# A change to a kernel

A Trainium2 kernel in raw Bass. Each change is traced through the code before it is run; then its result is given, and at the end why.

## The inputs

The reference program's inputs, by name, type and shape:

~~~text
x: float32 [32, 128, 128]
ctx_768: float32 [32, 128, 96]
L0_xattn_ln1_g: float32 [128]
L0_xattn_ln1_b: float32 [128]
L0_xattn_Wq1: float32 [128, 1024]
L0_xattn_Wk1: float32 [128, 1024]
L0_xattn_Wv1: float32 [128, 1024]
L0_xattn_Wo1: float32 [1024, 128]
L0_xattn_bo1: float32 [128]
L0_xattn_ln2_g: float32 [128]
L0_xattn_ln2_b: float32 [128]
L0_xattn_Wq2: float32 [128, 1024]
L0_xattn_Wk2: float32 [96, 1024]
L0_xattn_Wv2: float32 [96, 1024]
L0_xattn_Wo2: float32 [1024, 128]
L0_xattn_bo2: float32 [128]
L0_xattn_ln3_g: float32 [128]
L0_xattn_ln3_b: float32 [128]
L0_xattn_Wp: float32 [128, 1024]
L0_xattn_bp: float32 [1024]
L0_xattn_Wf2: float32 [512, 128]
L0_xattn_bf2: float32 [128]
L1_xattn_Wq: float32 [128, 128]
L1_xattn_bq: float32 [128]
L1_xattn_Wk: float32 [96, 128]
L1_xattn_bk: float32 [128]
L1_xattn_Wv: float32 [96, 128]
L1_xattn_bv: float32 [128]
L1_xattn_Wo: float32 [128, 128]
L1_xattn_bo: float32 [128]
L1_xattn_ln_g: float32 [128]
L1_xattn_ln_b: float32 [128]
L1_xattn_W1: float32 [128, 512]
L1_xattn_b1: float32 [512]
L1_xattn_W2: float32 [512, 128]
L1_xattn_b2: float32 [128]
L2_xattn_Wq: float32 [128, 1024]
L2_xattn_Wk: float32 [96, 1024]
L2_xattn_Wv: float32 [96, 1024]
L2_xattn_Wo: float32 [1024, 128]
L2_xattn_bo: float32 [128]
L2_xattn_gamma: float32 [128]
L2_xattn_beta: float32 [128]
L3_xattn_Wq: float32 [128, 128]
L3_xattn_Wk: float32 [128, 96]
L3_xattn_Wv: float32 [128, 96]
L3_xattn_Wo: float32 [128, 128]
L3_xattn_bo: float32 [128]
~~~

## The kernel

This version passes the check below. Parts that the changes do not touch are left out, as marked.

~~~python
from contextlib import ExitStack
from dataclasses import dataclass
import concourse.bass as bass
from concourse import mybir
FP32 = mybir.dt.float32
ALU = mybir.AluOpType
ACT = mybir.ActivationFunctionType
AX = mybir.AxisListType
BATCHES, TOKENS, DIM = 32, 128, 128
CTX = 96
HEADS = 16
WIDE = 64
NARROW = DIM // HEADS
INNER = HEADS * WIDE
EPS = 1e-5
FF_HIDDEN = 4 * DIM
# ... lines 17 to 22 stand in the diff
    def plus(self, k):
        return At(self.n + k, self.i)
    def times(self, per, k=0):
        if self.i is None:
            return per * self.n + k
        return self.i * per + (per * self.n + k)
    @property
    def index(self):
        return self.times(1)
class Ring:
    BANKS = 4
    def __init__(self, order, steps, batches, other_orders):
        self.batches = batches
        self.nth, self.fill, self.at_fill = {}, {}, []
        seen = {"act": 0, "dve": 0}
        self.per_step = dict.fromkeys(seen, 0)
        for _, _, engine in order:
            self.per_step[engine] += 1
        self.engine = {name: engine for name, _, engine in order}
        for step in steps:
            for name, lag, engine in other_orders.get(step, order):
                if 0 <= step + lag < batches:
                    seen[engine] += 1
                    self.nth[name, step + lag] = seen[engine]
                    self.fill[name, step + lag] = len(self.at_fill)
                    self.at_fill.append((engine, seen[engine]))
    def count(self, name, at):
        base = self.nth[name, at.n]
        return base if at.i is None else at.i * self.per_step[self.engine[name]] + base
    def bank(self, name, at):
        return self.fill[name, at.n] % self.BANKS
    def before(self, name, at):
        n = self.fill[name, at.n] - self.BANKS
        if n < 0:
            return None
        engine, base = self.at_fill[n]
        return engine, (base if at.i is None else at.i * self.per_step[engine] + base)
def pipeline(engine, step, first, last, steady_first, steady_last, before_loop=lambda: None):
    count = (steady_last - steady_first + 1) // 2 * 2
# ... lines 62 to 70 left out
def keep_clock(nc, to, ident, count):
    for _ in range(count):
        nc.tensor.matmul(to, ident[:, :], ident[:, :], start=True, stop=True)
def build(nc, a, out):
    ctx = ExitStack()
    with ctx:
        def sb(name, shape):
            return ctx.enter_context(nc.sbuf_tensor(name, shape, FP32))
        def sem(name):
            return ctx.enter_context(nc.semaphore(name))
        x = sb("x", [TOKENS, BATCHES, DIM])
        ctxT = sb("ctxT", [CTX + 1, BATCHES, TOKENS])
        ident = sb("ident", [128, 128])
        ones_row = CTX
        W = {}
# ... lines 86 to 94 left out
        bq = sb("bq", [128, 1])
        head_mask = sb("head_mask", [128, SLOT_HEADS])
        quad_mask = sb("quad_mask", [128, 4])
# ... lines 98 to 103 left out
        norm = {n: (sb(f"{n}_g", [DIM, 1]), sb(f"{n}_b", [DIM, 1])) for n in ("ln1", "ln2", "ln3", "L1_ln", "L2_ln")}
        bias = {n: sb(f"bias_{n}", [128, DIM]) for n in ("L0a", "L0b", "L0ff", "L1", "L1ff", "L2", "L3")}
        minus_half = sb("minus_half", [128, 1])
        eps = sb("eps", [128, 1])
# ... lines 108 to 114 left out
        loaded = {g: sem(f"loaded_{g}") for g in groups}
        stored = sem("stored")
        loads = dict.fromkeys(loaded, 0)
        def load(queue, group, dst, src):
            loads[group] += 16
            queue.dma_start(dst, src).then_inc(loaded[group], 16)
# ... lines 121 to 133 left out
        with nc.Block() as block:
            @block.sync
            def _(sp):
                load(sp, "x_early", x[:, 0:early, :], x_dram[:, 0:early, :])
                load_norm(sp, "ln1", "ln1", "L0_xattn_ln1_g", "L0_xattn_ln1_b")
                for w in ("q", "k"):
                    load(sp, "L0a_qk", W["L0a", w][:, :], a[f"L0_xattn_W{w}1"])
            @block.gpsimd
            def _(pool):
                nc.gpsimd.memset(ident[:, :], 0.0).then_inc(consts_ready, 1)
                pool.wait_ge(consts_ready, 1)
                nc.gpsimd.affine_select(out=ident[:, :], in_=ident[:, :], compare_op=ALU.not_equal, fill=1.0,
                                        base=0, pattern=[[-1, 128]], channel_multiplier=1).then_inc(consts_ready, 1)
                nc.gpsimd.memset(minus_half[:, :], -0.5).then_inc(consts_ready, 1)
                nc.gpsimd.memset(eps[:, :], EPS).then_inc(consts_ready, 1)
                pool.wait_ge(consts_ready, 4)
        def later_loads(sp):
# ... lines 151 to 155 left out
            for w in ("q", "k", "v", "o"):
                src = a[f"L3_xattn_W{w}"]
# ... lines 158 to 182 left out
        with nc.sbuf_tensor("ctx_rows", [TOKENS, BATCHES, CTX], FP32) as ctx_rows:
            with nc.allow_non_contiguous_dma(reason="a few hundred bias elements, once"):
                attention(nc, "L0a", x, x, None, W["L0a", "q"], W["L0a", "k"], W["L0a", "v"], W["L0a", "o"],
                          ident, minus_half, eps, bias["L0a"], norm["ln1"], head=WIDE, kv_rows=DIM,
                          scale=WIDE ** -0.5, waits=[(loaded["x_early"], 16), (loaded["ln1"], 16 * 2)],
                          tensor_waits=[(loaded["L0a_qk"], 16 * 2)],
                          late_weights=(loaded["L0a"], L0A_LATE), late_x=(loaded["x"], X_LATE),
                          sync_program=later_loads)
            with ExitStack() as work:
                banks = work.enter_context(nc.psum_tensor("setup_banks", [128, 8, BANK], FP32))
                block = work.enter_context(nc.Block())
                @block.gpsimd
                def _(pool):
                    nc.gpsimd.memset(ctxT[ones_row:ones_row + 1, :, :], 1.0).then_inc(mask_ready, 1)
                    pool.wait_ge(mask_ready, 1)
                    nc.gpsimd.memset(head_mask[:, :], 1.0).then_inc(mask_ready, 1)
                    steps = 2
                    for lo in (0, 64):
                        for base, sign in ((0, 1), (NARROW - 1, -1)):
                            pool.wait_ge(mask_ready, steps)
                            part = head_mask[lo:lo + 64, :]
# ... lines 204 to 207 left out
                    pool.wait_ge(mask_ready, steps)
                    nc.gpsimd.tensor_tensor(quad_mask[:, :], head_mask[:, 0:4], head_mask[:, 4:8],
                                            ALU.add).then_inc(mask_ready, 1)
                    pool.wait_ge(mask_ready, steps + 1)
                @block.tensor
                def _(pe):
                    pe.wait_ge(loaded["ctx"], 16)
                    for n in range(BATCHES // 4):
                        if n >= 4:
                            pe.wait_ge(ctx_bank_copied["act" if n % 2 else "dve"], (n - 4) // 2 + 1)
                        for k in range(4):
                            last = nc.tensor.transpose(banks[0:CTX, 4 + n % 4, 128 * k:128 * k + 128],
                                                       ctx_rows[:, 4 * n + k, :], ident[:, :])
                        last.then_inc(ctx_bank_full, 1)
                    pe.wait_ge(loaded["L3"], 16 * 5)
                    for n, (w, cols) in enumerate((("q", DIM), ("k", CTX), ("v", CTX), ("o", DIM))):
                        nc.tensor.transpose(banks[0:cols, n, 0:DIM], W["L3", w][:, 0:cols],
                                            ident[:, :]).then_inc(w3_bank_full, 1)
                def copy_ctx(n):
                    return (ctxT[0:CTX, 4 * n:4 * n + 4, :],
                            banks[0:CTX, 4 + n % 4, :].rearrange("p (b t) -> p b t", b=4))
                @block.vector
                def _(dve):
                    for n in range(0, BATCHES // 4, 2):
                        dve.wait_ge(ctx_bank_full, n + 1)
                        nc.vector.tensor_copy(*copy_ctx(n)).then_inc(ctx_bank_copied["dve"], 1)
                    for n, (w, rows) in enumerate((("q", DIM), ("k", CTX), ("v", CTX), ("o", DIM))):
                        dve.wait_ge(w3_bank_full, n + 1)
                        nc.vector.tensor_copy(W["L3", w + "T"][0:rows, :], banks[0:rows, n, 0:DIM])
                @block.scalar
                def _(act):
                    for n in range(1, BATCHES // 4, 2):
                        act.wait_ge(ctx_bank_full, n + 1)
                        nc.scalar.activation(*copy_ctx(n), ACT.Copy).then_inc(ctx_bank_copied["act"], 1)
        attention(nc, "L0b", x, x, ctxT, W["L0b", "q"], W["L0b", "k"], W["L0b", "v"], W["L0b", "o"],
                  ident, minus_half, eps, bias["L0b"], norm["ln2"], head=WIDE, kv_rows=CTX, scale=WIDE ** -0.5,
                  waits=[(loaded["L0b"], loads["L0b"])])
# ... lines 245 to 253 stand in the diff
                     kv_rows=CTX, norm=norm["L2_ln"], out_scale=WIDE ** -0.5)
        narrow = Layer("L3", W["L3", "qT"], W["L3", "kT"], W["L3", "vT"], W["L3", "oT"], bias["L3"],
                       scale=NARROW ** -0.5, kv_rows=CTX)
        wide_and_narrow(nc, wide, narrow, x, ctxT, ident, minus_half, eps, quad_mask,
                        [(loaded["L2"], loads["L2"]), (loaded["L3"], loads["L3"])], (out_dram, stored))
def attention(nc, layer, x, dst, ctxT, wq, wk, wv, wo, ident, minus_half, eps, bias_o, norm, *, head, kv_rows,
              scale, waits, tensor_waits=None, q_bias=None, head_mask=None, out_scale=1.0, late_weights=None,
              late_x=None, sync_program=None, store=None):
    wide = head == WIDE
    residual = dst is x
    self_attention = ctxT is None
    if wide:
        order = [("q0", 2, "act"), ("k0", 2, "act"), ("Wo", -1, "dve"), ("T0", 0, "act"), ("T1", 0, "act"),
                 ("q1", 2, "act"), ("k1", 2, "act"), ("T2", 0, "act"), ("T3", 0, "act"),
                 ("v0", 1, "dve"), ("v1", 1, "dve"), ("hT", 3, "dve"), ("PV0", 0, "dve"), ("PV1", 0, "dve")]
    else:
        order = [("PV0", -1, "dve"), ("hT", 3, "dve"), ("qk", 2, "act"), ("T0", 0, "act"), ("T1", 0, "act"),
                 ("Wo", -1, "dve"), ("T2", 0, "act"), ("T3", 0, "act"), ("v0", 1, "act"), ("iT", 0, "act")]
    first, last = -4, BATCHES
    steady_first, steady_last = 3, BATCHES - 5
    if wide:
        other_orders = {}
    else:
        other_orders = {t: [order[2], order[1]] + order[3:] for t in (-1, 0)}
    ring = Ring(order, range(first, last + 1), BATCHES, other_orders)
    chunks = INNER // 128
    half_rows = 64
# ... lines 281 to 283 left out
    GROUP = 4
    QUAD = DIM // 4
    SKEW = QUAD + NARROW
    def here(at, lag):
        return 0 <= at.n + lag < BATCHES
    with ExitStack() as ctx:
        def sb(name, shape):
            return ctx.enter_context(nc.sbuf_tensor(f"{layer}_{name}", shape, FP32))
        def sem(name):
            return ctx.enter_context(nc.semaphore(f"{layer}_{name}"))
        rows_h = sb("rows_h", [TOKENS, DIM])
        hT = sb("hT", [DIM, 2, TOKENS])
        cT = None if self_attention else sb("cT", [kv_rows, 2, TOKENS])
        if wide:
            qT = sb("qT", [128, 2, chunks, TOKENS])
            kT = sb("kT", [128, 2, chunks, TOKENS])
            v = sb("v", [TOKENS, 2, INNER])
            oT = sb("oT", [128, chunks, TOKENS])
        else:
            qT = sb("qT", [128, 2, TOKENS])
            kT = sb("kT", [128, 2, TOKENS])
            k_apart = sb("k_apart", [128, 2, SLOT_HEADS, TOKENS])
            v = sb("v", [TOKENS, 2, 4, 4 * SKEW])
            oT = sb("oT", [128, 1, TOKENS])
            inv_wide = sb("inv_wide", [TOKENS, 2, HEADS, NARROW])
            invT = sb("invT", [128, TOKENS])
        probs = sb("probs", [TOKENS, PROBS_0 + PROBS_1, SLOT_HEADS, TOKENS])
        probsT = sb("probsT", [TOKENS, HEADS, TOKENS])
# ... lines 312 to 314 left out
        table_loader = sb("table_loader", [TOKENS, 1])
# ... lines 316 to 318 left out
        row_max = sb("row_max", [TOKENS, 2, SLOT_HEADS])
        neg_max = sb("neg_max", [TOKENS, SLOT_HEADS])
        sums = sb("sums", [TOKENS, 2, 2, GROUP])
        inv_sum = sb("inv_sum", [TOKENS, 2, 2, GROUP])
        scores = ctx.enter_context(nc.psum_tensor(f"{layer}_scores", [TOKENS, 2, 2, GROUP, TOKENS], FP32))
        ring_banks = ctx.enter_context(nc.psum_tensor(f"{layer}_ring", [128, Ring.BANKS, BANK], FP32))
        filled = {"act": sem("ring_filled_act"), "dve": sem("ring_filled_dve")}
        emptied = {"act": sem("ring_emptied_act"), "dve": sem("ring_emptied_dve")}
# ... lines 327 to 329 left out
        rows_h_ready = sem("rows_h_ready")
        if not self_attention:
            cT_ready = sem("cT_ready")
        if residual:
            x_bias_ready = sem("x_bias_ready")
        scores_full = [sem("scores_full_0"), sem("scores_full_1")]
        max_ready = [sem("max_ready_0"), sem("max_ready_1")]
        neg_max_ready = sem("neg_max_ready")
        shifted = sem("shifted")
        exp_ready = [sem("exp_ready_0"), sem("exp_ready_1")]
        sum_ready = sem("sum_ready")
        inverted = [sem("inverted_0"), sem("inverted_1")]
        if wide:
            divided = sem("divided")
        else:
            v_cleared = sem("v_cleared")
            keys_apart = sem("keys_apart")
            inv_wide_ready = sem("inv_wide_ready")
        block = ctx.enter_context(nc.Block())
        def slot_probs(at, s):
            return probs[:, PROBS_0 + at.n % PROBS_1 if s == 1 else at.n % PROBS_0, :, :]
        def bank(name, at):
            return ring_banks[:, ring.bank(name, at), :]
        def await_filled(engine, name, at):
            engine.wait_ge(filled[ring.engine[name]], ring.count(name, at))
        def await_emptied(engine, name, at):
            engine.wait_ge(emptied[ring.engine[name]], ring.count(name, at))
        def steps(engine, step):
            def before_loop():
                if late_x:
                    engine.wait_ge(*late_x)
            pipeline(engine, step, first, last, steady_first, steady_last, before_loop)
# ... lines 362 to 364 left out
        def _(pe):
            idle_bank = scores[:, 0, 0, 0, :]
            keep_clock(nc, idle_bank, ident, START_COUNT)
            for semaphore, value in tensor_waits or waits:
                pe.wait_ge(semaphore, value)
            def start_fill(name, at):
                before = ring.before(name, at)
                if before:
                    pe.wait_ge(emptied[before[0]], before[1])
                return bank(name, at)
            def filled_by(instruction, name):
                instruction.then_inc(filled[ring.engine[name]], 1)
            def score(at, s):
                p = at.n % 2
                if wide:
                    await_emptied(pe, f"q{s}", at)
                    await_emptied(pe, f"k{s}", at)
                else:
                    pe.wait_ge(keys_apart, at.times(1, 1))
                if at.n >= 1 and s == 1:
                    pe.wait_ge(shifted, at.times(1, 0))
                for i in range(GROUP if wide else 1):
                    for r in range(2):
                        if at.n >= 1 and s == 0 and i == 0:
                            pe.wait_ge(exp_ready[0], at.times(2, r - 1))
# ... lines 390 to 434 left out
            def values(at, n):
                if late_weights and at.n == 0 and n == 0:
                    pe.wait_ge(*late_weights)
                to = start_fill(f"v{n}", at)
                cols = BANK if wide else DIM
                filled_by(nc.tensor.matmul(to[:, 0:cols], kv_source(at), wv[0:kv_rows, cols * n:cols * (n + 1)],
                                           start=True, stop=True), f"v{n}")
# ... lines 442 to 470 left out
            def transpose_h(at):
                pe.wait_ge(rows_h_ready, at.times(1, 1))
                filled_by(nc.tensor.transpose(start_fill("hT", at)[:, 0:TOKENS], rows_h[:, :], ident[:, :]), "hT")
# ... lines 474 to 540 left out
            def copied(to, src):
                nc.scalar.activation(to, src, ACT.Copy).then_inc(emptied["act"], 1)
# ... lines 543 to 572 left out
            def values(at):
                if at.n == 0:
                    act.wait_ge(v_cleared, 1)
                await_filled(act, "v0", at)
                copied(v[:, at.n % 2, :, :].rearrange("p g (j k) -> p g j k", k=SKEW)[:, :, :, 0:NARROW],
                       bank("v0", at)[:, 0:DIM].rearrange("p (g j d) -> p g j d", j=4, d=NARROW))
            def turned_probs(at, n):
                await_filled(act, f"T{n}", at)
                copied(probsT[:, GROUP * n:GROUP * (n + 1), :].rearrange("p h t -> p (h t)"), bank(f"T{n}", at))
# ... lines 582 to 619 left out
        def _(dve):
# ... lines 621 to 638 left out
            def row_maxima(at, s):
                dve.wait_ge(scores_full[s], at.times(1, 1))
                nc.vector.tensor_reduce(row_max[:, s, :], slot(s), AX.X, ALU.max).then_inc(max_ready[s], 1)
                dve.wait_ge(max_ready[s], at.times(1, 1))
            def negate_maxima(at):
                if at.n >= 1:
                    dve.wait_ge(exp_ready[0], at.times(2, 0))
                nc.vector.tensor_scalar(neg_max[:, :], row_max[:, 0, :], -scale, None,
                                        ALU.mult).then_inc(neg_max_ready, 1)
            def subtract_maxima(at):
                if not wide and at.n >= 1:
                    await_filled(dve, "T3", at.plus(-1))
                nc.vector.tensor_tensor(slot_probs(at, 1), slot(1),
                                        row_max[:, 1, :].unsqueeze(2).to_broadcast([TOKENS, SLOT_HEADS, TOKENS]),
                                        ALU.subtract).then_inc(shifted, 1)
# ... lines 654 to 675 left out
            def weighted_wide(at, s):
                await_filled(dve, f"PV{s}", at)
                nc.vector.tensor_copy(oT[:, GROUP * s:GROUP * (s + 1), :].rearrange("p c t -> p (c t)"),
                                      bank(f"PV{s}", at)).then_inc(emptied["dve"], 1)
            def weighted_narrow(at):
                await_emptied(dve, "iT", at)
                await_filled(dve, "PV0", at)
                nc.vector.tensor_tensor(oT[:, 0, :], bank("PV0", at)[:, 0:TOKENS], invT[:, :],
                                        ALU.mult).then_inc(emptied["dve"], 1)
            def turned_h(at):
                await_filled(dve, "hT", at)
                src = bank("hT", at)[:, 0:TOKENS]
                if norm is None:
                    nc.vector.tensor_copy(hT[:, at.n % 2, :], src).then_inc(emptied["dve"], 1)
                else:
                    nc.vector.tensor_scalar(hT[:, at.n % 2, :], src, norm[0][:, :], norm[1][:, :],
                                            ALU.mult, ALU.add).then_inc(emptied["dve"], 1)
            def finish(at):
                await_filled(dve, "Wo", at)
# ... lines 695 to 705 left out
                done.then_inc(emptied["dve"], 1)
# ... lines 707 to 754 left out
        def _(pool):
            for semaphore, value in waits:
                pool.wait_ge(semaphore, value)
            def inverse_deviation(at):
                p = at.n % 2
                pool.wait_ge(moments_ready, at.times(1, 1))
                if at.n >= 2:
                    pool.wait_ge(rows_h_ready, at.times(1, -1))
                nc.gpsimd.tensor_tensor(var_eps[:, p, :], moments[:, p, 1:2], eps[:, :], ALU.add).then_inc(var_ready, 1)
# ... lines 764 to 766 left out
            def copy_rows(at):
                if at.n >= 1:
                    await_filled(pool, "hT", at.plus(-1))
                nc.gpsimd.tensor_copy(rows_h[:, :], x[:, at.index, :]).then_inc(rows_h_ready, 1)
            def add_bias(at):
                if late_weights and at.n == 0:
                    pool.wait_ge(*late_weights)
                if at.n >= 2:
                    await_emptied(pool, "Wo", at.plus(-2))
                nc.gpsimd.tensor_tensor(x_bias[:, at.n % 2, :], x[:, at.index, :], bias_o[:, :],
                                        ALU.add).then_inc(x_bias_ready, 1)
            def stage_context(at):
                if at.n >= 2:
                    await_filled(pool, last_v, at.plus(-2))
                nc.gpsimd.tensor_copy(cT[0:kv_rows, at.n % 2, :],
                                      ctxT[0:kv_rows, at.index, :]).then_inc(cT_ready, 1)
            def set_keys_apart(at):
                p = at.n % 2
                await_emptied(pool, "qk", at)
                nc.gpsimd.tensor_tensor(k_apart[:, p, :, :],
                                        kT[:, p, :].unsqueeze(1).to_broadcast([128, SLOT_HEADS, TOKENS]),
                                        head_mask[:, :].unsqueeze(2).to_broadcast([128, SLOT_HEADS, TOKENS]),
                                        ALU.mult).then_inc(keys_apart, 1)
            def divide(at, s):
                pool.wait_ge(inverted[s], at.times(1, 1))
                to = slot_probs(at, s).rearrange("p (r i) k -> p r i k", r=2)
                nc.gpsimd.tensor_tensor(to, to, inv_sum[:, :, s, :].unsqueeze(3)
                                        .to_broadcast([TOKENS, 2, GROUP, TOKENS]), ALU.mult).then_inc(divided, 1)
            def step(t):
                if wide and here(t, 0):
                    divide(t, 1)
                if norm is not None and here(t, 4):
                    inverse_deviation(t.plus(4))
                if norm is None and here(t, 3):
                    copy_rows(t.plus(3))
                if not self_attention and here(t, 3) and not here(t, 1):
                    stage_context(t.plus(3))
                if not wide and here(t, 2):
                    set_keys_apart(t.plus(2))
                if residual and here(t, 1):
                    add_bias(t.plus(1))
                if wide and t.n == -1:
                    divide(t.plus(1), 0)
                if not self_attention and here(t, 3) and here(t, 1):
                    stage_context(t.plus(3))
                if wide and here(t, 1) and t.n != -1:
                    divide(t.plus(1), 0)
            steps(pool, step)
        if store is not None:
            @block.sync
            def _(sp):
                out_dram, stored = store
                for b in range(BATCHES):
# ... lines 820 to 838 stand in the diff
             ("n.PV", -3, "dve"), ("n.Wo", -3, "dve"), ("n.hT", -1, "act"), ("w.q1", 2, "act"), ("w.k1", 2, "act"),
             ("w.T2", 0, "act"), ("w.T3", 0, "act"), ("n.qk", -1, "act"), ("w.v0", 1, "dve"), ("w.v1", 1, "dve"),
             ("n.v", -2, "act"), ("w.hT", 3, "dve"), ("w.PV0", 0, "dve"), ("w.PV1", 0, "dve")]
    first, last = -4, BATCHES + 2
    steady_first, steady_last = 5, BATCHES - 5
    ring = Ring(order, range(first, last + 1), BATCHES, {})
    chunks = INNER // 128
    half_rows = 64
    GROUP = 4
    QUAD = DIM // 4
    SKEW = QUAD + NARROW
    def here(at, lag):
        return 0 <= at.n + lag < BATCHES
    with ExitStack() as ctx:
        def sb(name, shape):
            return ctx.enter_context(nc.sbuf_tensor(f"{W.name}{N.name}_{name}", shape, FP32))
        def sem(name):
            return ctx.enter_context(nc.semaphore(f"{W.name}{N.name}_{name}"))
        w_rows_h = sb("w_rows_h", [TOKENS, DIM])
        w_hT = sb("w_hT", [DIM, 2, TOKENS])
        w_cT = sb("w_cT", [W.kv_rows, 2, TOKENS])
        w_qT = sb("w_qT", [128, 2, chunks, TOKENS])
        w_kT = sb("w_kT", [128, 2, chunks, TOKENS])
        w_v = sb("w_v", [TOKENS, 2, INNER])
        w_oT = sb("w_oT", [128, chunks, TOKENS])
        w_probs = sb("w_probs", [TOKENS, 2, 2, SLOT_HEADS, TOKENS])
        w_probsT = sb("w_probsT", [TOKENS, HEADS, TOKENS])
        w_x_bias = sb("w_x_bias", [TOKENS, 2, DIM])
        stats = sb("stats", [TOKENS, 2, 6])
        wait_carrier = sb("wait_carrier", [TOKENS, 1])
        table_loader = sb("table_loader", [TOKENS, 1])
# ... lines 870 to 893 left out
        scores = ctx.enter_context(nc.psum_tensor(f"{W.name}{N.name}_scores", [TOKENS, 2, 2, GROUP, TOKENS], FP32))
        ring_banks = ctx.enter_context(nc.psum_tensor(f"{W.name}{N.name}_ring", [128, Ring.BANKS, BANK], FP32))
        filled = {"act": sem("ring_filled_act"), "dve": sem("ring_filled_dve")}
        emptied = {"act": sem("ring_emptied_act"), "dve": sem("ring_emptied_dve")}
# ... lines 898 to 917 left out
        block = ctx.enter_context(nc.Block())
        def bank(name, at):
            return ring_banks[:, ring.bank(name, at), :]
        def await_filled(engine, name, at):
            engine.wait_ge(filled[ring.engine[name]], ring.count(name, at))
        def await_emptied(engine, name, at):
            engine.wait_ge(emptied[ring.engine[name]], ring.count(name, at))
        def steps(engine, step):
            pipeline(engine, step, first, last, steady_first, steady_last)
# ... lines 927 to 931 left out
        def _(pe):
            keep_clock(nc, scores[:, 0, 0, 0, :], ident, START_COUNT)
            for semaphore, value in waits:
                pe.wait_ge(semaphore, value)
            def start_fill(name, at):
                before = ring.before(name, at)
                if before:
                    pe.wait_ge(emptied[before[0]], before[1])
                return bank(name, at)
            def filled_by(instruction, name):
                instruction.then_inc(filled[ring.engine[name]], 1)
            def w_score(at, s):
                await_emptied(pe, f"w.q{s}", at)
                await_emptied(pe, f"w.k{s}", at)
# ... lines 946 to 1123 left out
            def copied(to, src):
                nc.scalar.activation(to, src, ACT.Copy).then_inc(emptied["act"], 1)
# ... lines 1126 to 1440 left out
        def _(sp):
            out_dram, stored = store
            for b in range(BATCHES):
                await_emptied(sp, "n.Wo", At(b))
                sp.dma_start(out_dram[:, b, :], x[:, b, :]).then_inc(stored, 16)
            sp.wait_ge(stored, 16 * BATCHES)
def feed_forward(nc, layer, x, src, w_in, w_out, b_in, bias_out, norm, ident, minus_half, eps, *, gated, waits):
    SIZE = 2
    GROUPS = BATCHES // SIZE
    CHUNKS = FF_HIDDEN // 128
    add_src = src is not x
    stats_first = (-2, -1) if gated else (-2,)
    def here(at, lag):
        return 0 <= at.n + lag < GROUPS
    with ExitStack() as ctx:
        def sb(name, shape):
            return ctx.enter_context(nc.sbuf_tensor(f"{layer}_{name}", shape, FP32))
        def sem(name):
            return ctx.enter_context(nc.semaphore(f"{layer}_{name}"))
        stats = sb("stats", [TOKENS, 2, SIZE, 6])
        wait_carrier = sb("wait_carrier", [TOKENS, 1])
        table_loader = sb("table_loader", [TOKENS, 1])
# ... lines 1463 to 1465 left out
        rows_h = sb("rows_h", [TOKENS, SIZE, DIM])
        hT = sb("hT", [DIM, 2, SIZE * TOKENS])
# ... lines 1468 to 1489 left out
        block = ctx.enter_context(nc.Block())
        def steps(engine, step):
            pipeline(engine, step, -3, GROUPS - 1, 2, GROUPS - 4)
# ... lines 1493 to 1536 left out
            def step(t):
                if t.n == -1:
                    transpose_rows(t.plus(2))
                if here(t, 1):
                    expand(t.plus(1))
                if here(t, 2) and t.n != -1:
                    transpose_rows(t.plus(2))
                if here(t, 0):
                    contract(t)
# ... lines 1546 to 1564 left out
            def step(t):
                if here(t, 1):
                    activate(t.plus(1))
# ... lines 1568 to 1603 left out
            def finish(at):
                dve.wait_ge(out_full, at.times(1, 1))
                dve.wait_ge(base_ready, at.times(SIZE, SIZE))
                nc.vector.tensor_tensor(x[:, bass.ds(at.times(SIZE), SIZE), :],
                                        out_banks[:, at.n % 2, 0:SIZE * DIM].rearrange("p (k d) -> p k d", k=SIZE),
                                        base[:, at.n % 2, :, :], ALU.add).then_inc(out_added, 1)
# ... lines 1610 to 1652 left out
            def step(t):
                if here(t, 3):
                    inverse_deviation(t.plus(3))
                if here(t, 1):
                    residual(t.plus(1))
# ... lines 1658 to 1666 left out
        value = _np.ascontiguousarray(inputs[name])
# ... lines 1668 to 1672 left out
    done = _run(nc, [arrays], core_ids=[0])
    return done.results[0]["out_x"]
~~~

## The check

Each version is built for the chip and then run in the instruction-level simulator with its race detector on. The run must end, and the outputs must be finite and agree with the reference within bounds. A version can fail by a data race, a semaphore race, a deadlock, NaN or inf, wrong values, a read of memory that it has not written, or a refusal by the build. The simulator fills memory that was never written with NaN and refuses most reads of bytes that still belong to an earlier tile. The race detector takes semaphore waits and drains, with what follows from them, as order. Queue order serves between TensorE's matmuls and transposes, except in the row-tile case below; on another engine it does not order a compute instruction's write after an earlier compute instruction's read, whatever the distance. It also counts as data races, when nothing orders them, two engines on one PSUM bank and 32-partition quadrant, reads included; two matmuls from different row tiles of one tiling mode into one bank and quadrant; and two Pool instructions in which different Q7 cores both read or both write the same 16 partitions, the cores being counted from each operand's start partition. A wait on an engine's compute instruction covers its earlier compute instructions. Most reads of SBUF or PSUM bytes last written under another tensor's name are refused, padding included.

## Change 1, to the kernel above

~~~diff
--- before.py
+++ after.py
@@ -17,6 +17,19 @@
 BANK = 512
 START_COUNT = 10
 SLOT_HEADS = 8
+@dataclass
+class Layer:
+    name: str
+    wq: object
+    wk: object
+    wv: object
+    wo: object
+    bias: object
+    scale: float
+    kv_rows: int
+    norm: object = None
+    q_bias: object = None
+    out_scale: float = 1.0
 class At:
     def __init__(self, n, i=None):
         self.n, self.i = n, i
@@ -245,9 +258,9 @@
         feed_forward(nc, "L0ff", x, x, wp, wf2, bp, bias["L0ff"], norm["ln3"], ident, minus_half, eps, gated=True,
                      waits=[(loaded["L0ff"], loads["L0ff"])])
         with nc.sbuf_tensor("y", [TOKENS, BATCHES, DIM], FP32) as y:
-            attention(nc, "L1", x, y, ctxT, W["L1", "q"], W["L1", "k"], W["L1", "v"], W["L1", "o"],
-                      ident, minus_half, eps, bias["L1"], None, head=NARROW, kv_rows=CTX + 1, scale=NARROW ** -0.5,
-                      waits=[(loaded["L1"], loads["L1"])], q_bias=bq, head_mask=head_mask)
+            text = Layer("L1", W["L1", "q"], W["L1", "k"], W["L1", "v"], W["L1", "o"], bias["L1"],
+                         scale=NARROW ** -0.5, kv_rows=CTX + 1, q_bias=bq)
+            narrow_attention(nc, text, x, y, ctxT, ident, quad_mask, [(loaded["L1"], loads["L1"])])
             feed_forward(nc, "L1ff", x, y, w1, w2, b1, bias["L1ff"], norm["L1_ln"], ident, minus_half, eps, gated=False,
                          waits=[(loaded["L1"], loads["L1"])])
         wide = Layer("L2", W["L2", "q"], W["L2", "k"], W["L2", "v"], W["L2", "o"], bias["L2"], scale=1.0,
@@ -820,19 +833,282 @@
                     await_emptied(sp, "Wo", At(b))
                     sp.dma_start(out_dram[:, b, :], dst[:, b, :]).then_inc(stored, 16)
                 sp.wait_ge(stored, 16 * BATCHES)
-@dataclass
-class Layer:
-    name: str
-    wq: object
-    wk: object
-    wv: object
-    wo: object
-    bias: object
-    scale: float
-    kv_rows: int
-    norm: object = None
-    q_bias: object = None
-    out_scale: float = 1.0
+def narrow_attention(nc, N, x, dst, ctxT, ident, head_mask, waits):
+    order = [("T0", 0, "act"), ("T1", 0, "act"), ("Wo", -1, "dve"), ("T2", 0, "act"), ("T3", 0, "act"),
+             ("qk", 2, "act"), ("v", 1, "dve"), ("hT", 3, "dve"), ("sum", 0, "dve"), ("PV", 0, "dve")]
+    first, last = -3, BATCHES
+    steady_first, steady_last = 3, BATCHES - 4
+    ring = Ring(order, range(first, last + 1), BATCHES, {})
+    GROUP = 4
+    QUAD = DIM // 4
+    SKEW = QUAD + NARROW
+    def here(at, lag):
+        return 0 <= at.n + lag < BATCHES
+    with ExitStack() as ctx:
+        def sb(name, shape):
+            return ctx.enter_context(nc.sbuf_tensor(f"{N.name}_{name}", shape, FP32))
+        def sem(name):
+            return ctx.enter_context(nc.semaphore(f"{N.name}_{name}"))
+        rows_h = sb("rows_h", [TOKENS, DIM])
+        hT = sb("hT", [DIM, 2, TOKENS])
+        cT = sb("cT", [N.kv_rows, 2, TOKENS])
+        qT = sb("qT", [128, 2, TOKENS])
+        kT = sb("kT", [128, 2, TOKENS])
+        k_apart = sb("k_apart", [128, 2, GROUP, TOKENS])
+        v = sb("v", [TOKENS, 2, 4, 4 * SKEW])
+        ones = sb("ones", [TOKENS, 4 * SKEW])
+        invT = sb("invT", [128, TOKENS])
+        oT = sb("oT", [128, TOKENS])
+        probs = sb("probs", [TOKENS, 2, 2, SLOT_HEADS, TOKENS])
+        probsT = sb("probsT", [TOKENS, HEADS, TOKENS])
+        table_loader = sb("table_loader", [TOKENS, 1])
+        row_max = sb("row_max", [TOKENS, 2, SLOT_HEADS])
+        neg_max = sb("neg_max", [TOKENS, GROUP])
+        scores = ctx.enter_context(nc.psum_tensor(f"{N.name}_scores", [TOKENS, 2, 2, GROUP, TOKENS], FP32))
+        ring_banks = ctx.enter_context(nc.psum_tensor(f"{N.name}_ring", [128, Ring.BANKS, BANK], FP32))
+        filled = {"act": sem("ring_filled_act"), "dve": sem("ring_filled_dve")}
+        emptied = {"act": sem("ring_emptied_act"), "dve": sem("ring_emptied_dve")}
+        rows_h_ready = sem("rows_h_ready")
+        cT_ready = sem("cT_ready")
+        scores_full = sem("scores_full")
+        max_ready = [sem("max_ready_0"), sem("max_ready_1")]
+        neg_max_ready = sem("neg_max_ready")
+        shifted = [sem("shifted_0"), sem("shifted_1")]
+        exp_biased = sem("exp_biased")
+        exp_ready = [sem("exp_ready_0"), sem("exp_ready_1")]
+        keys_apart = sem("keys_apart")
+        cleared = sem("cleared")
+        ones_ready = sem("ones_ready")
+        block = ctx.enter_context(nc.Block())
+        def bank(name, at):
+            return ring_banks[:, ring.bank(name, at), :]
+        def await_filled(engine, name, at):
+            engine.wait_ge(filled[ring.engine[name]], ring.count(name, at))
+        def await_emptied(engine, name, at):
+            engine.wait_ge(emptied[ring.engine[name]], ring.count(name, at))
+        def steps(engine, step):
+            pipeline(engine, step, first, last, steady_first, steady_last)
+        def by_group(tile):
+            return tile.rearrange("p (j k) -> p j k", k=SKEW)
+        @block.tensor
+        def _(pe):
+            keep_clock(nc, scores[:, 0, 0, 0, :], ident, START_COUNT)
+            for semaphore, value in waits:
+                pe.wait_ge(semaphore, value)
+            def start_fill(name, at):
+                before = ring.before(name, at)
+                if before:
+                    pe.wait_ge(emptied[before[0]], before[1])
+                return bank(name, at)
+            def filled_by(instruction, name):
+                instruction.then_inc(filled[ring.engine[name]], 1)
+            def score(at):
+                pe.wait_ge(keys_apart, at.times(1, 1))
+                if at.n >= 1:
+                    pe.wait_ge(exp_biased, at.times(1, 0))
+                    pe.wait_ge(shifted[0], at.times(1, 0))
+                    pe.wait_ge(shifted[1], at.times(1, 0))
+                p = at.n % 2
+                for g in range(4):
+                    r, s = divmod(g, 2)
+                    part = slice(QUAD * g, QUAD * (g + 1))
+                    last = nc.tensor.matmul(scores[:, s, r, :, :], qT[part, p, :], k_apart[part, p, :, :],
+                                            start=True, stop=True, tile_position=(QUAD * g, 0))
+                last.then_inc(scores_full, 1)
+            def transpose_probs(at, n):
+                s, r = divmod(n, 2)
+                if n == 0:
+                    pe.wait_ge(exp_biased, at.times(1, 1))
+                elif r == 1 - s:
+                    pe.wait_ge(exp_ready[s], at.times(1, 1))
+                to = start_fill(f"T{n}", at)
+                for i in range(GROUP):
+                    last = nc.tensor.transpose(to[:, TOKENS * i:TOKENS * (i + 1)],
+                                               probs[:, at.n % 2, s, GROUP * r + i, :], ident[:, :])
+                filled_by(last, f"T{n}")
+            def queries_keys(at):
+                await_emptied(pe, "hT", at)
+                pe.wait_ge(cT_ready, at.times(1, 1))
+                to = start_fill("qk", at)
+                nc.tensor.matmul(to[:, 0:TOKENS], N.wq[:, :], hT[:, at.n % 2, :], start=True, stop=True)
+                filled_by(nc.tensor.matmul(to[:, TOKENS:2 * TOKENS], N.wk[0:N.kv_rows, :],
+                                           cT[0:N.kv_rows, at.n % 2, :], start=True, stop=True), "qk")
+            def values(at):
+                to = start_fill("v", at)
+                filled_by(nc.tensor.matmul(to[:, 0:DIM], cT[0:N.kv_rows, at.n % 2, :], N.wv[0:N.kv_rows, 0:DIM],
+                                           start=True, stop=True), "v")
+            def weigh(name, at):
+                if name == "sum":
+                    if at.n == 0:
+                        pe.wait_ge(ones_ready, 1)
+                    await_emptied(pe, "T3", at)
+                else:
+                    await_emptied(pe, "v", at)
+                to = start_fill(name, at)
+                for j in range(4):
+                    for g in range(4):
+                        r, s = divmod(g, 2)
+                        what = ones[:, :] if name == "sum" else v[:, at.n % 2, g, :]
+                        last = nc.tensor.matmul(to[QUAD * g:QUAD * (g + 1), 0:TOKENS],
+                                                what[:, QUAD * j:QUAD * (j + 1)],
+                                                probsT[:, SLOT_HEADS * s + GROUP * r + j, :],
+                                                start=j == 0, stop=j == 3, tile_position=(0, QUAD * g))
+                filled_by(last, name)
+            def transpose_h(at):
+                pe.wait_ge(rows_h_ready, at.times(1, 1))
+                filled_by(nc.tensor.transpose(start_fill("hT", at)[:, 0:TOKENS], rows_h[:, :], ident[:, :]), "hT")
+            def project_out(at):
+                await_emptied(pe, "PV", at)
+                filled_by(nc.tensor.matmul(start_fill("Wo", at)[:, 0:DIM], oT[:, :], N.wo[:, :],
+                                           start=True, stop=True), "Wo")
+            def step(t):
+                if here(t, 1):
+                    score(t.plus(1))
+                if here(t, 0):
+                    transpose_probs(t, 0)
+                    transpose_probs(t, 1)
+                if here(t, -1):
+                    project_out(t.plus(-1))
+                if here(t, 0):
+                    transpose_probs(t, 2)
+                    transpose_probs(t, 3)
+                if here(t, 2):
+                    queries_keys(t.plus(2))
+                if here(t, 1):
+                    values(t.plus(1))
+                if here(t, 3):
+                    transpose_h(t.plus(3))
+                if here(t, 0):
+                    weigh("sum", t)
+                    weigh("PV", t)
+            steps(pe, step)
+        @block.scalar
+        def _(act):
+            nc.scalar.activation(table_loader[:, :], ident[:, 0:1], ACT.Exp)
+            def copied(to, src):
+                nc.scalar.activation(to, src, ACT.Copy).then_inc(emptied["act"], 1)
+            def exponentiate_biased(at):
+                act.wait_ge(neg_max_ready, at.times(1, 1))
+                for i in range(GROUP):
+                    done = nc.scalar.activation(probs[:, at.n % 2, 0, i, :], scores[:, 0, 0, i, :], ACT.Exp,
+                                                scale=N.scale, bias=neg_max[:, i:i + 1])
+                done.then_inc(exp_biased, 1)
+            def exponentiate_shifted(at, s):
+                act.wait_ge(shifted[s], at.times(1, 1))
+                part = probs[:, at.n % 2, s, GROUP * (1 - s):SLOT_HEADS, :]
+                nc.scalar.activation(part, part, ACT.Exp, scale=N.scale).then_inc(exp_ready[s], 1)
+            def projections(at):
+                p = at.n % 2
+                await_filled(act, "qk", at)
+                if at.n >= 2:
+                    act.wait_ge(keys_apart, at.times(1, -1))
+                src = bank("qk", at)
+                nc.scalar.activation(qT[:, p, :], src[:, 0:TOKENS], ACT.Identity, bias=N.q_bias[:, :])
+                copied(kT[:, p, :], src[:, TOKENS:2 * TOKENS])
+            def turned_probs(at, n):
+                await_filled(act, f"T{n}", at)
+                copied(probsT[:, GROUP * n:GROUP * (n + 1), :].rearrange("p h t -> p (h t)"), bank(f"T{n}", at))
+            def step(t):
+                if here(t, 0):
+                    for n in range(4):
+                        turned_probs(t, n)
+                if here(t, 2):
+                    projections(t.plus(2))
+                if here(t, 1):
+                    exponentiate_biased(t.plus(1))
+                    exponentiate_shifted(t.plus(1), 0)
+                    exponentiate_shifted(t.plus(1), 1)
+            steps(act, step)
+        @block.vector
+        def _(dve):
+            for semaphore, value in waits:
+                dve.wait_ge(semaphore, value)
+            nc.vector.memset(v[:, :, :, :], 0.0)
+            nc.vector.memset(ones[:, :], 0.0).then_inc(cleared, 1)
+            dve.wait_ge(cleared, 1)
+            nc.vector.memset(by_group(ones[:, :])[:, :, 0:NARROW], 1.0).then_inc(ones_ready, 1)
+            def row_maxima(at, s):
+                dve.wait_ge(scores_full, at.times(1, 1))
+                nc.vector.tensor_reduce(row_max[:, s, :], scores[:, s, :, :, :].rearrange("p r i k -> p (r i) k"),
+                                        AX.X, ALU.max).then_inc(max_ready[s], 1)
+                dve.wait_ge(max_ready[s], at.times(1, 1))
+            def negate_maxima(at):
+                if at.n >= 1:
+                    dve.wait_ge(exp_biased, at.times(1, 0))
+                nc.vector.tensor_scalar(neg_max[:, :], row_max[:, 0, 0:GROUP], -N.scale, None,
+                                        ALU.mult).then_inc(neg_max_ready, 1)
+            def subtract_maxima(at, s):
+                heads = slice(GROUP * (1 - s), SLOT_HEADS)
+                nc.vector.tensor_tensor(probs[:, at.n % 2, s, heads, :],
+                                        scores[:, s, :, :, :].rearrange("p r i k -> p (r i) k")[:, heads, :],
+                                        row_max[:, s, heads].unsqueeze(2)
+                                        .to_broadcast([TOKENS, heads.stop - heads.start, TOKENS]),
+                                        ALU.subtract).then_inc(shifted[s], 1)
+            def values(at):
+                await_filled(dve, "v", at)
+                nc.vector.tensor_copy(v[:, at.n % 2, :, :].rearrange("p g (j k) -> p g j k", k=SKEW)[:, :, :, 0:NARROW],
+                                      bank("v", at)[:, 0:DIM].rearrange("p (g j d) -> p g j d", j=4, d=NARROW)
+                                      ).then_inc(emptied["dve"], 1)
+            def divide(at):
+                await_filled(dve, "sum", at)
+                nc.vector.reciprocal(invT[:, :], bank("sum", at)[:, 0:TOKENS]).then_inc(emptied["dve"], 1)
+                await_emptied(dve, "sum", at)
+                await_filled(dve, "PV", at)
+                nc.vector.tensor_tensor(oT[:, :], bank("PV", at)[:, 0:TOKENS], invT[:, :],
+                                        ALU.mult).then_inc(emptied["dve"], 1)
+            def turned_h(at):
+                await_filled(dve, "hT", at)
+                nc.vector.tensor_copy(hT[:, at.n % 2, :], bank("hT", at)[:, 0:TOKENS]).then_inc(emptied["dve"], 1)
+            def finish(at):
+                await_filled(dve, "Wo", at)
+                nc.vector.tensor_tensor(dst[:, at.index, :], bank("Wo", at)[:, 0:DIM], N.bias[:, :],
+                                        ALU.add).then_inc(emptied["dve"], 1)
+            def step(t):
+                if here(t, 1):
+                    row_maxima(t.plus(1), 0)
+                    negate_maxima(t.plus(1))
+                if here(t, -1):
+                    finish(t.plus(-1))
+                if here(t, 1):
+                    subtract_maxima(t.plus(1), 0)
+                    row_maxima(t.plus(1), 1)
+                    subtract_maxima(t.plus(1), 1)
+                    values(t.plus(1))
+                if here(t, 3):
+                    turned_h(t.plus(3))
+                if here(t, 0):
+                    divide(t)
+            steps(dve, step)
+        @block.gpsimd
+        def _(pool):
+            for semaphore, value in waits:
+                pool.wait_ge(semaphore, value)
+            def copy_rows(at):
+                if at.n >= 1:
+                    await_filled(pool, "hT", at.plus(-1))
+                nc.gpsimd.tensor_copy(rows_h[:, :], x[:, at.index, :]).then_inc(rows_h_ready, 1)
+            def stage_context(at):
+                if at.n >= 2:
+                    await_filled(pool, "v", at.plus(-2))
+                nc.gpsimd.tensor_copy(cT[0:N.kv_rows, at.n % 2, :],
+                                      ctxT[0:N.kv_rows, at.index, :]).then_inc(cT_ready, 1)
+            def set_keys_apart(at):
+                p = at.n % 2
+                await_emptied(pool, "qk", at)
+                nc.gpsimd.tensor_tensor(k_apart[:, p, :, :],
+                                        kT[:, p, :].unsqueeze(1).to_broadcast([128, GROUP, TOKENS]),
+                                        head_mask[:, :].unsqueeze(2).to_broadcast([128, GROUP, TOKENS]),
+                                        ALU.mult).then_inc(keys_apart, 1)
+            def step(t):
+                if here(t, 3):
+                    copy_rows(t.plus(3))
+                if here(t, 3) and not here(t, 1):
+                    stage_context(t.plus(3))
+                if here(t, 2):
+                    set_keys_apart(t.plus(2))
+                if here(t, 3) and here(t, 1):
+                    stage_context(t.plus(3))
+            steps(pool, step)
 def wide_and_narrow(nc, W, N, x, ctxT, ident, minus_half, eps, head_mask, waits, store):
     order = [("w.q0", 2, "act"), ("w.k0", 2, "act"), ("n.T0", -3, "act"), ("n.T1", -3, "act"), ("w.Wo", -1, "dve"),
              ("n.T2", -3, "act"), ("n.T3", -3, "act"), ("w.T0", 0, "act"), ("w.T1", 0, "act"), ("n.iT", -3, "act"),
~~~

### Trace

1. Hunks.
   - `Layer` moves from after `attention` to just before `At`, with the same fields.
   - The L1 call now builds `text = Layer("L1", ...)` and calls `narrow_attention(...)` with `quad_mask` in place of `head_mask`.
   - New `narrow_attention`: a 10-fill order on 4 ring banks, 4 score banks, two probs slots, `ones`, `invT`, `k_apart` with 4 heads, and new semaphores and programs for four engines.

2. Layout. `g = 2r+s`. Scores for quad g go to `scores[:, s, r, :, :]`, which is 4 x 128 fp32 = 2048 bytes, one bank per g. So the four row tiles `(32g, 0)` write four different banks, and each bank always gets the same row tile. `keep_clock` writes bank (0,0) with a full 128-row tile, which is another tiling mode, and queue order serves there. No row-tile conflict.

3. Is `quad_mask` the right mask? It is `head_mask[:, 0:4] + head_mask[:, 4:8]`, with head_mask built per 64-row half with NARROW = 8. Some of its lines are left out, but the L3 layer already receives it. Row p then gets 1 in column (p//8)%4, so quad g's column j selects head 4g+j. Pool writes it in the setup block and waits `steps + 1` before the block ends.

4. Weighing. Values sit at columns 40j..40j+7, and the slice `32*j:32*j+32` puts them at offsets 0, 8, 16, 24. `probsT[:, 8s+4r+j]` matches `4*n+i` with n = 2s+r. `v` is filled as `(g j d)`, head 4g+j. For "sum", ones in the same places give every one of the 128 output rows its own head's sum, so `reciprocal` meets no zero. The four column tiles share a bank in different quadrants. The Trainium skill's PSUM page makes the zero region bank x written quadrants, so `start=j == 0` of one g does not clear another's.

5. Softmax. s=0, heads 0:4 use `exp(scale*s - scale*max)` through `neg_max`; s=0 4:8 and s=1 0:8 use the shifted copy. All 16 heads are covered. Transposes: n=0 waits `exp_biased`, n=1 waits `exp_ready[0]`, n=2 waits `exp_ready[1]`, and n=3 follows n=2's wait.

6. Ring order. The PE step issues T0, T1, Wo, T2, T3, qk, v, hT, sum, PV, exactly `order`. ACT empties T0..T3, qk; DVE empties Wo, v, hT, sum, PV. Per step this is act 5, dve 5. Two steps make 20 fills, and 20 % 4 = 0, so banks repeat under an unroll by two. Steady steps 3 to 28 (26 steps) need t-1 >= 0 and t+3 <= 31, both true. The body of `pipeline` is left out.

7. Do the ring waits deadlock? In step t: T0 waits for v of t-1, T1 for hT, Wo for sum, T2 for PV, T3 for T0, qk for T1, v for Wo, hT for T2, sum for T3, PV for qk. DVE reaches Wo after `row_maxima(t+1, 0)`, whose scores PE issued first in step t. ACT reaches qk after T3; its `keys_apart` wait at t+2 is value t+1, supplied by Pool in step t-2. PE's next score needs `exp_biased` and both `shifted`, which need only fills already issued. No cycle in steady state.

8. Prologue. Step -3: copy_rows(0), stage_context(0), hT(0). Step -2: Pool does copy_rows(1), then stage_context(1) with no wait, then set_keys_apart(0), which awaits qk(0). PE has cT_ready 1 and the emptied hT(0). Step -1: score(0) finds keys_apart 1; stage_context(2) stands after set_keys_apart(1) and waits v(0), filled that step. Closed.

   Last steps: step 30 drops qk and hT, giving T0, T1, Wo, T2, T3, v, sum, PV. sum waits for Wo and PV for T2, both emptied before their need. Step 32 holds only Wo(31).

9. Does ACT collide with DVE in the score banks? After `neg_max_ready`, ACT reads `scores[:, 0, 0, i, :]`, bank 0. DVE then reads heads 4:8 of s=0, bank 1, and later banks 2 and 3. DVE returns to bank 0 only after `scores_full` for the next batch, and PE had awaited `exp_biased` and both `shifted` before that write. Bank 0 is never shared.

10. DVE against its own reads, where queue order does not serve.
    - `row_max`: the next tensor_reduce waits `scores_full`, behind PE's waits on `shifted[0]`, `shifted[1]` and `exp_biased`. The last follows `neg_max_ready`, so the negate read is covered too.
    - `invT`: reciprocal(t+1) waits the filled sum; earlier on PE, project_out(t) awaited the emptied PV(t), which is the multiply reading `invT`.
    - `neg_max`: direct wait on `exp_biased`.
    - Read after write: `max_ready` and `await_emptied(dve, "sum", at)` close it.
    - The two clears: `cleared` rides on the second and covers the `v` memset before any copy.

11. Buffers with two slots, and `probsT` and `oT` with one.
    - `probs`: subtract(t+1) reuses t-1's slot. DVE has waited PV(t-1), behind those transposes on PE. ACT's biased write follows its wait for T3(t).
    - `qT`, `kT`, `k_apart`: filled qk(t+2) follows score(t) on PE, and `keys_apart` covers Pool's read of kT. Score's read of qT is ordered because `keys_apart` follows the emptied qk, which is later on ACT than the qT write.
    - `hT`: the read at t+1 is before the fill hT(t+3).
    - `cT`: wait on v of at-2, which follows that batch's qk.
    - `v`: filled v(t+1) follows PV(t-1).
    - `probsT`: T0(t+1) follows weigh(t).
    - `oT`: PV(t+1) follows project_out(t).

12. Pool. Every operand starts at partition 0, so core numbers agree. `rows_h` reuse waits hT of at-1. No operand is PSUM.

13. First writes under the new names: `ones` and `v` are cleared over their full width, and `probs`, `probsT`, `oT`, `invT` and the masks are fully written before reading. ACT does not wait for the load of `q_bias`, but its filled qk comes from PE after `loaded["L1"]`, the only load wait the removed call had. `dst = Wo + bias` is written for all 32 batches before L1ff. Whether the old code scaled the query bias stands in lines left out; adding it before the scaled exp is the plain formula.

14. Space: `k_apart` halves to 4 KiB, `inv_wide` goes, probs is 16 KiB, `ones` adds 640 bytes. The total cannot be formed.

15. Nothing found fails. The riskiest access is DVE's overwrite of `row_max` and `invT` after its own reads, closed by `pe.wait_ge(shifted[...])` and `await_emptied(pe, "PV", at)`. What remains is the unseen weight layouts. The forecast is a pass.

Verdict before the run: it passes the check (chance of passing: 88 in 100).

### Result

The version passed the check. It also gave the right result on a Trainium2 chip.

## Why change 1 passed

A near version failed with a data race:

~~~text
PsumBankConflict: PSUM bank conflict (core 0): PE WRITE(L1_ring) and the earlier DVE READ(L1_ring) both use PSUM bank 4, partitions 0-31, and nothing orders them: the earlier instruction is DVE instruction #1363 and engine PE is only synchronized with DVE instructions through #1361.
Prior Instruction I-6516 : DVE TensorCopy wait:S[L1_ring_filled_dve]>=R[DVE_tmp_6513] out=[dt.float32@L1_hT_set+128:[[256, 128], [1, 128]]] in=[dt.float32@L1_ring_set:[[2048, 128], [1, 128]]]  update:S[L1_ring_emptied_dve]++1
[cut]
~~~

From that version to this one (the hunks that bear on the fault; 3 others are left out):

~~~diff
--- before.py
+++ after.py
@@ -836,5 +836,5 @@
 def narrow_attention(nc, N, x, dst, ctxT, ident, head_mask, waits):
     order = [("T0", 0, "act"), ("T1", 0, "act"), ("Wo", -1, "dve"), ("T2", 0, "act"), ("T3", 0, "act"),
-             ("qk", 2, "act"), ("v", 1, "dve"), ("hT", 3, "dve"), ("PV", 0, "dve")]
+             ("qk", 2, "act"), ("v", 1, "dve"), ("hT", 3, "dve"), ("sum", 0, "dve"), ("PV", 0, "dve")]
     first, last = -3, BATCHES
     steady_first, steady_last = 3, BATCHES - 4
@@ -980,5 +980,6 @@
                     transpose_h(t.plus(3))
                 if here(t, 0):
-                    weigh(t)
+                    weigh("sum", t)
+                    weigh("PV", t)
             steps(pe, step)
         @block.scalar
~~~

The weakest place is the ring's period. `Ring.bank` returns `self.fill[name, at.n] % self.BANKS`, with no term for `at.i`. So a steady body issued again with a larger `at.i` keeps its banks, while `before` advances its counts. The rounding `// 2 * 2` points to two steps per body; the body of `pipeline` is left out. The fills of two steps must then be a multiple of 4.

The `order` line with `("sum", 0, "dve")` has 10 fills, 20 in two steps, and 20 % 4 = 0. The near version had 9, so 18 % 4 = 2.

Recounted for the near version: steps -3 to 2 fill 1 + 2 + 3 + 8 + 9 + 9 = 32. T0 of step 3 is fill 32, ring bank 0; hT of step 4 is fill 48, also ring bank 0. When the body repeats, T0 is fill 50 by count and waits for fill 46, qk, yet writes ring bank 0, where hT may still be read.

The message fits: a DVE TensorCopy with a register wait reads `L1_ring_set` at offset 0 into hT slot 1, which fits the hT of step 4, batch 7; the message does not name the batch. PE is synchronized only through #1361, not #1363. The PE instruction is cut, so T0 is likely. The rule against unordered use of one bank and quadrant comes from the message and the Trainium skill's PSUM page; the period comes from the code.

The trace in hindsight. The forecast was right. Step 6 decided it: it counted act 5 and dve 5 per step and wrote "20 % 4 = 0, so banks repeat under an unroll by two", the condition the near version breaks with 18. Step 15 named the reuse of `row_max` and `invT` as the riskiest access; the near run shows the ring's period to be a risk too, already closed by step 6. Steps 3, 6, 13 and 15 touch left-out lines: the building of `head_mask`, the body of `pipeline`, the old scaling of the query bias, and the weight layouts. The passing result settles these doubts for this version, in the simulator and, by its own run, on the chip.

To carry over. When a ring chooses its bank from the traced step alone and the steady body repeats, check after any change to the fill list that the fills of one body are a multiple of the bank count.
